# A change to a kernel

A Trainium2 kernel in raw Bass. Each change is traced through the code before it is run; then its result is given, and at the end why.

## The inputs

From the reference program:

~~~python
kernel_name = 'mk_gnn_resnorm_d4_gnn_r32_b4bd69'
~~~

The reference program's inputs, by name, type and shape:

~~~text
x: float32 [50000, 128]
src: int32 [50000]
dst: int32 [50000]
edge_attr_128: float32 [50000, 128]
edge_weight1: float32 [50000, 1]
L0_gnn_W: float32 [128, 128]
L0_gnn_b: float32 [128]
L0_gnn_ln_gamma: float32 [128]
L0_gnn_ln_beta: float32 [128]
L1_gnn_ln_in_g: float32 [128]
L1_gnn_ln_in_b: float32 [128]
L1_gnn_Wq: float32 [3, 128, 256]
L1_gnn_bq: float32 [3, 256]
L1_gnn_Wk: float32 [3, 128, 256]
L1_gnn_bk: float32 [3, 256]
L1_gnn_Wv: float32 [3, 128, 256]
L1_gnn_bv: float32 [3, 256]
L1_gnn_We: float32 [3, 1, 256]
L1_gnn_Wskip: float32 [3, 128, 128]
L1_gnn_bskip: float32 [3, 128]
L1_gnn_ln_g: float32 [3, 128]
L1_gnn_ln_b: float32 [3, 128]
L2_gnn_adj_norm_sp: float32 [1]
L2_gnn_W_l: float32 [128, 128]
L2_gnn_b_l: float32 [128]
L2_gnn_W_r: float32 [128, 128]
L2_gnn_gamma: float32 [128]
L2_gnn_beta: float32 [128]
L3_gnn_Wq: float32 [128, 128]
L3_gnn_bq: float32 [128]
L3_gnn_Wk: float32 [128, 128]
L3_gnn_bk: float32 [128]
L3_gnn_Wv: float32 [128, 128]
L3_gnn_bv: float32 [128]
L3_gnn_We: float32 [128, 128]
L3_gnn_Wskip: float32 [128, 128]
L3_gnn_bskip: float32 [128]
L3_gnn_Wbeta: float32 [384, 1]
L3_gnn_ln_gamma: float32 [128]
L3_gnn_ln_beta: float32 [128]
~~~

## The kernel

This version passes the check below. Parts that the changes do not touch are left out, as marked.

~~~python
from contextlib import ExitStack
import math
import concourse.bass as bass
import concourse.mybir as mybir
import numpy as np
F32 = mybir.dt.float32
BF16 = mybir.dt.bfloat16
F16 = mybir.dt.float16
I32 = mybir.dt.int32
ALU = mybir.AluOpType
ACT = mybir.ActivationFunctionType
AX = mybir.AxisListType
P = 128
D = 128
J = 7
U = 4
SCORE, SHARE = 2, 1
EAHEAD = 5
JN = 7
UB = 8
# ... lines 21 to 41 left out
def wait(eng, sem, value, passed=None):
    if isinstance(value, int) and value <= 0:
        return
    eng.wait_ge(sem, value)
    if passed is not None and not isinstance(value, int):
        eng.sem_inc(passed, 1)
# ... lines 48 to 58 left out
class Span:
    def __init__(self, blocks):
        self.TN, self.NB = blocks, blocks * UB
PIECES = 32
PLACES = 8
def pieces(table, n):
    return table.rearrange("(q r) d -> q r d", q=n)
END_COLS = P // J * J
END_BLOCKS = 4
class Net:
    def __init__(self, nc, args, outs):
# ... lines 70 to 74 left out
        self.NB = self.COLS // J
        self.T = self.NB // U
        self.TN = self.COLS // (JN * UB)
        self.BITS = (self.COLS - 1).bit_length()
        self.early = Span(1)
        self.names = 0
        self.sems = []
    def semaphore(self, what):
        handle = self.nc.alloc_semaphore(self.name(what))
        self.sems.append(handle)
        return handle
    def end_phase(self):
        self.nc.clear_and_free_semaphores(self.sems)
        self.nc.all_engine_barrier()
        self.sems = []
# ... lines 90 to 92 left out
def rows(table, j=JN):
    n = table.shape[0] // P * P
    return table[0:n].rearrange("(p b j) d -> p b (j d)", p=P, j=j)
def wide(col, n):
    return col.to_broadcast([P, n])
class Chunk:
    def __init__(self, k, t, u, lag=0):
        self.t, self.u = t, u + lag
        self.n = t * UB + self.u
        self.there = not isinstance(t, int) or 0 <= self.n < k.NB
    def slot(self, ring):
        return self.u % ring
    def count(self, per, more):
        return self.n * per + more
    def use(self, ring):
        return self.t * (UB // ring) + self.u // ring
def column(k, t, u, lag, j):
    return Chunk(k, t, u, lag + j // J), j % J
class Steps:
# ... lines 112 to 127 left out
    def before_form_without_wait(self, passed):
        if self.shared and not isinstance(self.chunk.t, int):
# ... lines 130 to 133 left out
class Order:
    def __init__(self, eng, sems, passed):
        self.eng, self.sems, self.passed = eng, sems, passed
        self.count, self.now = [0] * len(sems), 0
    def begin(self, turn):
        self.now = turn % len(self.sems)
        if self.count[self.now]:
            self.eng.wait_ge(self.sems[self.now], self.count[self.now])
            self.eng.sem_inc(self.passed, 1)
            self.eng.sem_clear(self.sems[self.now])
        self.count[self.now] = 0
    def put(self, ins):
        ins.then_inc(self.sems[self.now], 1)
        self.count[self.now] += 1
        return self.now, self.count[self.now]
    def land(self, mark):
        self.eng.wait_ge(self.sems[mark[0]], mark[1])
def walk(k, eng, one, lead, drain, cut=None):
    for u in range(-lead, 0):
        one(0, u)
    def body(t):
        for u in range(UB):
            one(t, u)
    turns(eng, k.TN, body, cut)
    for u in range(UB, UB + drain):
        one(k.TN - 1, u)
# ... lines 160 to 251 left out
def setup(k):
    nc, A = k.nc, k.a
    NB, COLS, T = k.NB, k.COLS, k.T
    early = k.early
    with ExitStack() as c:
# ... lines 257 to 262 left out
        slot_i, slot, end, upto = cols("slot_i", I32), cols("slot"), cols("end"), cols("upto")
        a0, a1, count, before = cols("a0"), cols("a1"), cols("count"), cols("before")
# ... lines 265 to 267 left out
        rec = sb("rec", [P, NB, FIELDS, J], I32)
# ... lines 269 to 282 left out
        idx = sb("idx", [P, UB, J], I32)
        got = sb("got", [P, UB, J, D])
# ... lines 285 to 293 left out
        raw_in = sem("raw_in")
        ended, end_turned, end_copied, end_out = [sem(n) for n in ("ended", "end_turned", "end_copied", "end_out")]
        bias_rest, bias_parts = sb("bias_rest", [3, D]), sb("bias_parts", [3, 3, D])
        idx_in = [sem(f"idx_in{u}") for u in range(UB)]
        got_in = [sem(f"got_in{u}") for u in range(UB)]
        put_out = [sem(f"put_out{u}") for u in range(UB)]
# ... lines 300 to 303 left out
        n_ext = k.NR
        ROWS, BASES, TURNED, TABLE, PART = range(1, 6)
        with nc.Block(no_gpsimd_drain=True) as b:
            @b.sync
            def _(sp):
                sp.dma_start(dst_i[:], flat(A["dst"][1 : 1 + n_ext])).then_inc(loaded, 16)
                sp.dma_start(nxt_i[:], flat(A["dst"][2 : 2 + n_ext])).then_inc(loaded, 16)
                sp.dma_start(prv_i[:], flat(A["dst"][0:n_ext])).then_inc(loaded, 16)
# ... lines 312 to 331 stand in the diff
                             rec[:].rearrange("p b f j -> p (b f j)")).then_inc(stored, 16)
                sp.dma_start(k.info.rearrange("(p c) f -> p (c f)", p=P), info[:].rearrange("p c f -> p (c f)")).then_inc(stored, 16)
# ... lines 334 to 341 stand in the diff
                pool.memset(k.ones[:], 1.0).then_inc(pooled, 1)
                pool.memset(k.ones_bf[:], 1.0).then_inc(pooled, 1)
                pool.memset(k.root[:], -0.5).then_inc(pooled, 1)
                pool.memset(k.eps[:, 0:1], PieceNorm.LN_SCALE * EPS).then_inc(pooled, 1)
                pool.memset(k.eps[:, 1:2], PieceNorm.LN_SCALE * EPS / 4).then_inc(pooled, 1)
                pool.memset(upper[:], 1.0).then_inc(pooled, 1)
                pool.memset(lower[:], 1.0).then_inc(pooled, 1)
                pool.wait_ge(pooled, 8)
# ... lines 350 to 362 left out
                    pool.wait_ge(pooled, 10 + n)
                def one(t, u):
                    ch, i = Chunk(early, t, u), u % UB
                    wait(pool, idx_in[i], (ch.use(UB) + 1) * 16, passed)
                    wait(pool, put_out[i], ch.use(UB) * 16, passed)
                    for j in range(J):
                        pool.indirect_dma_start(got[:, i, j, :], None, A["x"],
                                                bass.IndirectOffsetOnAxis(ap=idx[:, i, j : j + 1], axis=0)).then_inc(got_in[i], 16)
# ... lines 371 to 378 stand in the diff
                    ins = act.activation(end_t[0:n, i, :], part_ps[0:n, i * P : (i + 1) * P], ACT.Copy)
                ins.then_inc(end_copied, 1)
                act.wait_ge(end_copied, 1)
                for i in range(END_BLOCKS):
                    a, z = i * END_COLS, min((i + 1) * END_COLS, COLS)
                    for s in range(3):
                        act.dma_start(k.end_rows[a:z, s, :], end_t[0 : z - a, i, :]).then_inc(end_out, 16)
                act.wait_ge(placed, 1)
# ... lines 387 to 400 left out
            def _(dve):
# ... lines 402 to 499 left out
                dve.wait_ge(counted, NB)
# ... lines 501 to 575 left out
                dve.wait_ge(raw_in, 16 * len(k.raw.loads))
# ... lines 577 to 580 left out
            def _(pe):
# ... lines 582 to 599 left out
                def body(t):
                    for u in range(U):
                        blk = t * U + u
                        chunk(blk, u, isinstance(blk, int) and blk == 0, isinstance(blk, int) and blk == NB - 1)
# ... lines 604 to 624 left out
class LogNorm:
    SETS = 1
    def __init__(self, k, c, i):
        sb = lambda n, s, d=F32: c.enter_context(k.nc.sbuf_tensor(k.name(n), s, d))
        self.k = k
        self.raw = sb(f"raw{i}", [P, JN, 6])
# ... lines 631 to 642 left out
    def stats(self, dve, step, c, v):
        i = c.slot(RING)
        step(*[dve.bn_stats(out=self.raw[:, r, :], in_=v[:, r, :]) for r in range(JN)])
        step.before_form_without_wait(self.passed)
        step(*[dve.bn_aggr(out=self.mv[:, r, :], in_=self.raw[:, r, :]) for r in range(JN)])
# ... lines 648 to 680 left out
class PieceNorm:
    LN_SCALE = 2.0 ** (2.0 / 3.0)
    LIFT = 1.5 * 2.0 ** (1.0 / 3.0)
    def __init__(self, k, c, i, halved=False):
# ... lines 685 to 687 left out
        self.raw = sb(f"raw{i}", [P, JN, 6])
# ... lines 689 to 696 left out
    def stats(self, dve, order, v, rows=range(JN), c=None):
        if c is not None and rows[0] == 0:
            wait(dve, self.radicand, c.count(1, 0))
        for r in rows:
            ins = dve.bn_stats(out=self.raw[:, r, :], in_=v[:, r, :])
        if rows[-1] == JN - 1:
            self.taken = order.put(ins)
    def sums(self, dve, order, c):
        order.land(self.taken)
        for r in range(JN):
            ins = dve.bn_aggr(out=self.mv[:, c.slot(RING), r, :], in_=self.raw[:, r, :])
# ... lines 708 to 750 left out
        self.raw = sb(f"raw{i}", [P, JN, 6])
# ... lines 752 to 778 left out
class Flow:
    def __init__(self, k, c, n_in, n_out, n_src, fields=True):
# ... lines 781 to 787 left out
        if n_src:
            self.z = self.ring("z", RING)
            self.xt = c.enter_context(nc.sbuf_tensor(k.name("xt"), [P, 2, n_src, 4 * D], F32))
# ... lines 791 to 801 left out
        self.got = [sem(f"got{u}") for u in range(UB)]
# ... lines 803 to 809 left out
    def wait_rec(self, eng, c):
        eng.wait_ge(self.rec_in[c.slot(UB)], (c.use(UB) + 1) * 16)
    def wait_loaded(self, eng, c):
        eng.wait_ge(self.loaded[c.slot(UB)], (c.use(UB) + 1) * 16 * self.n_loaded)
    def wait_got(self, eng, c):
        eng.wait_ge(self.got[c.slot(UB)], (c.use(UB) + 1) * 16 * JN * self.n_got)
    def wait_stored(self, eng, c):
        wait(eng, self.stored[c.slot(RING)], c.use(RING) * 16 * self.n_out)
    def wait_z(self, dve, c):
        dve.wait_ge(self.z_in, c.count(NG, NG))
    def run(self, ins, gathers, outs, srcs, weights, dve_stages, act_stages, pool_stages, prep=False, pe_stages=(), sp_stages=(),
# ... lines 821 to 830 left out
        with nc.Block(no_gpsimd_drain=True) as b:
            @b.sync
            def _(sp):
                def one(t, u):
                    c = chunk(t, u, LEAD)
                    if c.there:
                        wait(sp, self.finished, c.count(1, 1 - UB), self.passed)
                        if self.fields:
                            sp.dma_start(self.rec[:, c.slot(UB)].rearrange("p f j -> p (f j)"),
                                         k.meta[:, c.n].rearrange("p f j -> p (f j)")).then_inc(self.rec_in[c.slot(UB)], 16)
                        if bring:
                            bring(sp, c)
                        for tile, table in ins:
                            sp.dma_start(tile[:, c.slot(UB)].rearrange("p j d -> p (j d)"),
                                         rows(table)[:, c.n, :]).then_inc(self.loaded[c.slot(UB)], 16)
                    run_stages(sp, sp_stages, t, u)
                    if sp_after and isinstance(t, int) and t == 0 and u in sp_after:
                        sp_after[u](sp)
                    c = chunk(t, u, -DRAIN)
                    if c.there:
                        wait(sp, self.finished, c.count(1, 1), self.passed)
                        for i, table in enumerate(outs):
                            sp.dma_start(rows(table)[:, c.n, :],
                                         self.o[i][:, c.slot(RING)].rearrange("p j d -> p (j d)")).then_inc(self.stored[c.slot(RING)], 16)
                if sp_begin:
                    sp_begin(sp)
                walk(k, sp, one, LEAD, DRAIN, cut)
                for u in range(RING):
                    sp.wait_ge(self.stored[u], k.NB // RING * 16 * len(outs))
# ... lines 860 to 862 left out
            def _(pe):
# ... lines 864 to 887 left out
                def one(t, u):
                    if n_src:
                        for g in range(NG):
                            nxt = chunk(t, u, 1 + (g + 1) // NG)
                            if nxt.there:
                                turn(nxt, (g + 1) % NG)
                            c = chunk(t, u, 1)
                            if c.there:
                                product(c, g)
                    run_stages(pe, pe_stages, t, u)
                if pe_begin:
                    pe_begin(pe)
                walk(k, pe, one, LEAD, DRAIN, cut)
            @b.scalar
            def _(act):
# ... lines 903 to 917 left out
                def one(t, u):
                    half = len(act_stages) // 2
                    for g in range(NG):
                        if n_src:
                            nxt = chunk(t, u, 1 + (g + 1) // NG)
                            if nxt.there:
                                carry_turned(nxt, (g + 1) % NG)
                        run_stages(act, act_stages[:half] if g == 0 else act_stages[half:], t, u)
                        if n_src:
                            c = chunk(t, u, 1)
                            if c.there:
                                carry_product(c, g)
                walk(k, act, one, LEAD, DRAIN, cut)
            @b.gpsimd
            def _(pool):
                def gather(pool, c):
                    i = c.slot(UB)
                    wait(pool, self.rec_in[i], (c.use(UB) + 1) * 16, self.passed)
                    for j in range(J):
                        for tile, table, f in gathers:
                            pool.indirect_dma_start(tile[:, i, j, :], None, table,
                                                    bass.IndirectOffsetOnAxis(ap=self.rec[:, i, f, j : j + 1], axis=0)).then_inc(self.got[i], 16)
                stages = ([(AHEAD, fetch or gather)] if fetch or gathers else []) + list(pool_stages)
                walk(k, pool, lambda t, u: run_stages(pool, stages, t, u), LEAD, DRAIN, cut)
            @b.vector
            def _(dve):
# ... lines 944 to 946 left out
                def one(t, u):
                    for step, (lag, stage) in zip(steps, dve_stages):
                        c = chunk(t, u, lag)
                        if c.there:
                            step.at(c)
                            stage(dve, step, c)
                            step.end()
                walk(k, dve, one, LEAD, DRAIN, cut)
class RowNorm:
    def __init__(self, k, c, i, halved=False):
# ... lines 957 to 959 left out
        self.raw, self.mv = sb(f"row_raw{i}", [P, 6]), sb(f"row_mv{i}", [P, 2])
        self.asked, self.rooted = k.semaphore(f"row_asked{i}"), k.semaphore(f"row_rooted{i}")
    def run(self, dve, step, v, o):
        step(dve.bn_stats(out=self.raw[:], in_=v))
        step(dve.bn_aggr(out=self.mv[:], in_=self.raw[:]))
# ... lines 965 to 977 left out
class Raw:
    def __init__(self, k, c):
        A = k.a
        sb = lambda n, s, d=F32: c.enter_context(k.nc.sbuf_tensor(k.name(n), s, d))
        bc = lambda n: A[n].partition_broadcast(P)
        self.loads = [(k.w_skip[:], A["L0_gnn_W"]), (k.b_skip[:], A["L0_gnn_b"].partition_broadcast(3)),
                      (k.ln_g[:], bc("L0_gnn_ln_gamma")), (k.ln_b[:], bc("L0_gnn_ln_beta"))]
        self.conv = []
        for l in range(k.L):
            w, columns = sb("raw_w", [P, 7 * D]), sb("raw_columns", [P, 2])
            self.conv.append((w, columns))
            for i, n in enumerate(("Wq", "Wk", "Wv")):
                self.loads.append((w[:, 2 * i * D : 2 * (i + 1) * D], A["L1_gnn_" + n][l]))
            self.loads.append((w[:, 6 * D : 7 * D], A["L1_gnn_Wskip"][l]))
            for i, (first, n) in enumerate((("L1_gnn_ln_in_g", "L1_gnn_ln_g"), ("L1_gnn_ln_in_b", "L1_gnn_ln_b"))):
                self.loads.append((columns[:, i : i + 1], (A[first] if l == 0 else A[n][l - 1]).unsqueeze(1)))
        self.sage, self.sage_b = sb("raw_sage", [P, 2, D]), sb("raw_sage_b", [3, D])
        self.loads += [(self.sage[:, 0, :], A["L2_gnn_W_l"]), (self.sage[:, 1, :], A["L2_gnn_W_r"]),
# ... lines 996 to 1000 left out
        self.loads += [(kv[:, 0:D], A["L3_gnn_Wk"]), (ee[:, 0:D], A["L3_gnn_We"]), (q, A["L3_gnn_Wq"]), (own[:, 0:D], A["L3_gnn_Wskip"]),
                       (self.angle_v[:, 0, :], A["L3_gnn_Wv"]), (self.angle_v[:, 1, :], A["L3_gnn_We"])]
        for i, n in enumerate(("bq", "bk", "bv", "bskip")):
            self.loads.append((self.angle_b[:, i, :], A["L3_gnn_" + n].partition_broadcast(3)))
        for i in range(3):
            self.loads.append((self.angle_gate[:, i, :],
# ... lines 1007 to 1011 left out
class Prepare:
    def __init__(self, k, c, banks, rooms):
# ... lines 1014 to 1028 left out
        self.rows = [scratch(2, [1, 9 * D]) for l in range(L)]
# ... lines 1030 to 1036 left out
    def tensor(self, pe):
# ... lines 1038 to 1040 left out
        def products(l):
            own_v, q_b, p_k, _ = self.sets[l % 2]
            w, columns = k.raw.conv[l]
            b = self.rows[l]
# ... lines 1045 to 1066 left out
            for h in range(2):
                v = q_b[0:3, 2 * D : 3 * D]
                pe.matmul(v, columns[:, 1:2].to_broadcast([P, 3]), part(2, h), start=h == 0, stop=False)
# ... lines 1070 to 1083 left out
        for i in range(2):
            ins = pe.transpose(self.sets[1][0][:, i * D : (i + 1) * D], k.raw.sage[:, i, :], k.ident[:])
        ins.then_inc(self.turned, 1)
        pe.wait_ge(self.prepared, 1)
    def vector(self, dve):
        k, raw = self.k, self.k.raw
        step = Chain(dve, self.done)
        step(dve.memset(self.minus[:], -1.0))
        for l in range(k.L):
            columns = raw.conv[l][1]
            step(dve.tensor_scalar(self.only[:, l, :], k.spread[:], columns[:, 0:1], None, ALU.mult))
            step(dve.tensor_copy(self.spread[:, l, :], self.only[:, l, :]))
            step(dve.tensor_copy(self.spread[:, l, 0:1], columns[:, 1:2]))
# ... lines 1097 to 1112 left out
        split_in_three(step, dve, raw.sage_b, self.rest, self.parts, self.sage_b[:, 0, :], k.ident)
# ... lines 1114 to 1118 left out
    def gates(self, dve, step):
        k, raw, tmp = self.k, self.k.raw, self.tmp
        wb, b4, full = raw.angle_gate, raw.angle_b, self.full
        heads = lambda ap, w: ap.rearrange("p (h w) -> p h w", h=H_A, w=w)
        kv, ee, _, own = angle_parts(raw.angle)
# ... lines 1124 to 1129 left out
        with_gate(heads(kv[:, D:], V_A), raw.angle_v[:, 0, :], P)
        with_gate(heads(ee[:, D:], V_A), raw.angle_v[:, 1, :], P)
# ... lines 1132 to 1141 left out
    def bring(self, sp):
        A = self.k.a
        for l, b in enumerate(self.rows):
# ... lines 1145 to 1148 left out
    def put_away(self, sp):
# ... lines 1150 to 1152 left out
        pairs += [(k.sage_w, self.sage[:]), (k.sage_b, self.sage_b[:].rearrange("p r d -> p (r d)")),
                  (k.angle_w, k.raw.angle[:]), (k.angle_b, self.angle_b[:])]
# ... lines 1155 to 1158 left out
def gcn(k):
    nc, A = k.nc, k.a
    bc = lambda n: A[n].partition_broadcast(P)
    with ExitStack() as c:
# ... lines 1163 to 1172 left out
        put_out = [sem(f"put_out{u}") for u in range(RING)]
# ... lines 1174 to 1176 left out
        plain = lambda c: not isinstance(c.n, int) or c.n < k.early.NB
        def bring(sp, c):
            if plain(c):
                sp.dma_start(xs[:, c.slot(UB)], rows(k.xsrc)[:, c.n, :].rearrange("p (j d) -> p j d", j=J)).then_inc(xs_in[c.slot(UB)], 16)
            if isinstance(c.n, int) and c.n < PLACES:
                with nc.allow_non_contiguous_dma(reason="two words beside each row"):
                    sp.dma_start(pieces(k.x_info, PLACES)[c.n, :, D : D + 2], pieces(k.info.bitcast(F32), PLACES)[c.n]).then_inc(k.x_placed, 16)
        def fetch(pool, c):
# ... lines 1185 to 1191 stand in the diff
                source = bass.IndirectOffsetOnAxis(ap=n.rec[:, i, SRC, j : j + 1], axis=0)
                pool.indirect_dma_start(own[:, i, j, :], None, A["x"], mine).then_inc(n.got[i], 16)
                if plain(c):
                    pool.indirect_dma_start(where[:, i, j, :], None, k.info.bitcast(F32), source).then_inc(n.got[i], 16)
                else:
                    pool.indirect_dma_start(both[:, i, j, :], None, k.x_info, source).then_inc(n.got[i], 16)
        def weigh(act, c):
            i = c.slot(UB)
            if plain(c):
                act.wait_ge(xs_in[i], (c.use(UB) + 1) * 16)
# ... lines 1202 to 1204 left out
            wait(act, put_out[c.slot(RING)], c.use(RING) * 16)
# ... lines 1206 to 1220 left out
        def keep(sp, c):
            wait(sp, edged, c.count(1, 1), n.passed)
            sp.dma_start(rows(k.runs)[:, c.n, :], R(run, c).rearrange("p j d -> p (j d)")).then_inc(put_out[c.slot(RING)], 16)
            with nc.allow_non_contiguous_dma(reason="one of two words"):
                sp.dma_start(k.meta[:, c.n, SRC, :], where[:, c.slot(UB), :, 0].bitcast(I32)).then_inc(src_out[c.slot(UB)], 16)
        def kept(sp):
            for u in range(RING):
                sp.wait_ge(put_out[u], k.NB // RING * 16)
            for u in range(UB):
                sp.wait_ge(src_out[u], k.TN * 16)
# ... lines 1231 to 1240 left out
        def apply_second(act, c):
            n.wait_stored(act, c)
            act.wait_ge(src_out[c.slot(UB)], (c.use(UB) + 1) * 16)
# ... lines 1244 to 1314 left out
class Coef:
    def __init__(self, sb, H, small=1.0):
        self.H, self.small = H, small
        self.A = sb("cA", [P, 2, H, J + 1])
# ... lines 1319 to 1325 left out
        self.h = sb("ch", [P, H, J])
# ... lines 1327 to 1440 left out
def conv(k, l, table, out):
# ... lines 1442 to 1445 left out
    with ExitStack() as c:
# ... lines 1447 to 1470 left out
        got_in = [sem(f"got_in{u}") for u in range(UB)]
# ... lines 1472 to 1525 left out
        also = sb("also", [P, D])
        mt, zf, ef = [sb(x, [P, D]) for x in ("mt", "zf", "ef")]
        of = mt
# ... lines 1529 to 1535 left out
        with nc.Block(no_gpsimd_drain=True) as b:
            @b.sync
            def _(sp):
# ... lines 1539 to 1542 left out
                def one(t, u):
# ... lines 1544 to 1551 left out
                    if c.there:
# ... lines 1553 to 1556 left out
                        for a, z_ in ((0, 2), (3, 6)):
                            sp.dma_start(xd[:, c.slot(UB), a:z_, :].rearrange("p j d -> p (j d)"),
                                         rows(table)[:, c.n, a * D : z_ * D]).then_inc(xd_in[c.slot(UB)], 16)
                    c = Chunk(k, t, u, 2)
                    if c.there:
                        wait(sp, turned, c.count(J, 1 + J), passed)
                        sp.dma_start(flat(own[:, c.slot(2)]), rows(table)[:, c.n, :]).then_inc(own_in[c.slot(2)], 16)
# ... lines 1564 to 1570 left out
                    if c.there:
                        wait(sp, state_done, c.count(J, J), passed)
                        sp.dma_start(rows(k.states)[:, c.n, :], st[:, c.slot(RING)].rearrange("p j x -> p (j x)")).then_inc(kept[c.slot(RING)], 16)
                    c = Chunk(k, t, u, -STORE)
                    if c.there:
                        wait(sp, finished, c.count(1, 1), passed)
                        sp.dma_start(rows(out)[:, c.n, :], flat(o[:, c.slot(RING)])).then_inc(stored[c.slot(RING)], 16)
                walk(k, sp, one, EAHEAD, STORE, 1)
                for u in range(RING):
                    sp.wait_ge(kept[u], k.NB // RING * 16)
                    sp.wait_ge(stored[u], k.NB // RING * 16 + 16)
            @b.gpsimd
            def _(pool):
                def one(t, u):
                    c, c8, i = Chunk(k, t, u), Chunk(k, t, u, ADD), u % UB
                    if c.there:
                        wait(pool, rec_in[i], (c.use(UB) + 1) * 16, passed)
                    for j in range(J):
                        if last and j == 6 and c8.there:
                            wait(pool, lined, c8.count(1, 1), passed)
                            pool.dma_start(flat(y2[:, c8.slot(RING)]), rows(k.res)[:, c8.n, :], accum_op=ALU.add).then_inc(added[c8.slot(RING)], 16)
                        if not c.there:
                            continue
                        if shift and j == 6:
                            if isinstance(t, int) and t == 0 and u == 0:
                                pool.wait_ge(beta_in, 16 * J)
                            pool.dma_start(rows(k.res)[:, c.n, :], flat(beta), accum_op=ALU.add).then_inc(shifted, 16)
                        wait(pool, scored, c.count(J, j + 1 - 3 * J), passed)
                        pool.indirect_dma_start(xs[:, i, j, 0:D], None, table,
                                                bass.IndirectOffsetOnAxis(ap=rec[:, i, SRC, j : j + 1], axis=0)).then_inc(got_in[i], 16)
                        if j in targets:
                            pool.indirect_dma_start(xd[:, i, j, :], None, table,
                                                    bass.IndirectOffsetOnAxis(ap=rec[:, i, PLACE, j : j + 1], axis=0)).then_inc(got_in[i], 16)
                walk(k, pool, one, 0, -ADD if last else 0, 1)
                pool.wait_ge(turned, k.NB * J)
# ... lines 1606 to 1609 left out
                for u in range(RING):
                    pool.wait_ge(kept[u], k.NB // RING * 16)
# ... lines 1612 to 1618 left out
                for u in range(RING):
                    pool.wait_ge(stored[u], k.NB // RING * 16 + 16)
# ... lines 1621 to 1623 left out
                if shift:
                    pool.wait_ge(shifted, 16 * k.NB)
            @b.tensor
            def _(pe):
                def turn(c, i):
# ... lines 1629 to 1633 left out
                    if own_i == 0 and own_c.there:
                        pe.wait_ge(own_in[own_c.slot(2)], (own_c.use(2) + 1) * 16)
# ... lines 1636 to 1657 left out
                def value(c, j):
                    g = group_of(j)
                    a, z_ = GROUPS[g]
                    if j == a:
                        if g == 0:
                            pe.wait_ge(end_rows_in[c.slot(RING)], (c.use(RING) + 1) * 16 * NG)
# ... lines 1664 to 1672 left out
                def one(t, u):
                    for j in range(J):
                        for shift, step in ((1, turn), (0, product)):
                            c, i = column(k, t, u, SCORE, j + shift)
                            step(c, i)
                        for shift, step in ((-1, turn_state), (-2, value)):
                            c, i = column(k, t, u, 0, j + shift)
                            if c.there:
                                step(c, i)
# ... lines 1682 to 1684 left out
                pe.wait_ge(scored, k.NB * J)
# ... lines 1686 to 1688 left out
                pe.wait_ge(z_done, k.NB * NG)
# ... lines 1690 to 1696 left out
            def _(act):
# ... lines 1698 to 1706 left out
                def weigh(c, j):
                    r = c.slot(RING)
                    if j == 0:
                        act.wait_ge(shares, c.count(1, 1))
                        wait(act, kept[r], c.use(RING) * 16)
# ... lines 1712 to 1730 left out
                def one(t, u):
                    mid, c0, c1, c3, c5, c6 = [Chunk(k, t, u, lag) for lag in (SHARE, 0, -1, -3, -5, -6)]
                    for j in range(J):
# ... lines 1734 to 1744 left out
                        if j >= 3 and c3.there:
                            target = y2[:, c3.slot(RING)] if last else o[:, c3.slot(RING)]
                            if j == 3 and not last:
                                wait(act, stored[c3.slot(RING)], c3.use(RING) * 16 + 16)
# ... lines 1749 to 1754 left out
                        if last and c6.there and j < 3:
                            if j == 0:
                                wait(act, stored[c6.slot(RING)], c6.use(RING) * 16 + 16)
# ... lines 1758 to 1768 left out
            def _(dve):
# ... lines 1770 to 1782 left out
                def weight(c):
                    i = c.slot(UB)
                    dve.wait_ge(got_in[i], (c.use(UB) + 1) * GOT)
# ... lines 1786 to 1799 left out
                def fill(n, c):
                    i = c.slot(UB)
                    if n == 0:
                        wait(dve, got_in[i], (c.use(UB) + 1) * GOT, passed)
                        wait(dve, xd_in[i], (c.use(UB) + 1) * 32, passed)
# ... lines 1805 to 1839 left out
                def stats(c, rows):
                    if rows[0] in (GROUPS[0][0], GROUPS[1][0]):
                        dve.wait_ge(resid, c.count(NG, group_of(rows[0]) + 1))
# ... lines 1843 to 1847 left out
                def beside(c):
                    r = c.slot(RING)
                    wait(dve, kept[r], c.use(RING) * 16)
                    dve.tensor_copy(st[:, r, :, 2 * D : 2 * D + H], co.m[:, :, 1:].rearrange("p h j -> p j h"))
                    at["beside"] = order.put(dve.tensor_copy(st[:, r, :, 2 * D + H : KEPT], co.z[:, :, 1:].rearrange("p h j -> p j h")))
                def one(t, u):
                    ahead, mid, c, c1, c2, c3, c4, c5 = [Chunk(k, t, u, lag) for lag in (SCORE, SHARE, 0, -1, -2, -3, -4, -5)]
                    early = Chunk(k, t, u, SCORE + 1)
# ... lines 1856 to 1858 left out
                    for j in range(J):
# ... lines 1860 to 1889 left out
                        if last and c5.there and j in (1, 2):
                            if j == 1:
                                dve.wait_ge(added[c5.slot(RING)], (c5.use(RING) + 1) * 16)
# ... lines 1893 to 1920 left out
def sage(k):
    nc, A = k.nc, k.a
    table, out = k.tab[0], k.tab[1]
    with ExitStack() as c:
# ... lines 1925 to 1940 left out
        put_out = [sem(f"put_out{u}") for u in range(RING)]
# ... lines 1942 to 1945 left out
        def edges(dve, step, c):
# ... lines 1947 to 1949 left out
            wait(dve, put_out[r], c.use(RING) * 16)
# ... lines 1951 to 1957 left out
        def keep(sp, c):
            wait(sp, edged, c.count(1, 1), n.passed)
            sp.dma_start(rows(k.runs)[:, c.n, :], R(run, c).rearrange("p j d -> p (j d)")).then_inc(put_out[c.slot(RING)], 16)
        def kept(sp):
            for u in range(RING):
                sp.wait_ge(put_out[u], k.NB // RING * 16)
# ... lines 1964 to 2105 left out
def batch_norm(k):
    nc = k.nc
    with ExitStack() as c:
# ... lines 2109 to 2130 left out
        with nc.Block(no_gpsimd_drain=True) as b:
            @b.sync
            def _(sp):
                def one(t, u):
                    c = Chunk(k, t, u, LEAD)
                    if c.there:
                        i = c.slot(UB)
                        wait(sp, held, c.count(1, 1 - UB), passed)
                        sp.dma_start(flat(x0[:, i]), block(k.tab[1], c)).then_inc(loaded[i], 16)
                        sp.dma_start(flat(x1[:, i]), block(k.tab[0], c)).then_inc(loaded[i], 16)
                        sp.dma_start(mask[:, i, :], k.inner[:, k.NB - 1 - c.n, :]).then_inc(loaded[i], 16)
                    c = Chunk(k, t, u, -2)
                    if c.there:
                        r = c.slot(RING)
                        wait(sp, norm.applied, c.count(1, 1), passed)
                        sp.dma_start(block(k.res, c), flat(o[:, r])).then_inc(stored[r], 16)
                        wait(sp, held, c.count(1, 1), passed)
                        sp.dma_start(block(held_rows, c), flat(h[:, r])).then_inc(held_out[r], 16)
                walk(k, sp, one, LEAD, 2, 1)
                for u in range(RING):
                    sp.wait_ge(stored[u], k.NB // RING * 16)
                    sp.wait_ge(held_out[u], k.NB // RING * 16)
            @b.tensor
            def _(pe):
                def turn(c, g):
                    a, z = GROUPS[g]
                    if g == 0:
                        pe.wait_ge(loaded[c.slot(UB)], (c.use(UB) + 1) * 48)
# ... lines 2159 to 2171 left out
                def one(t, u):
                    for g in range(NG):
                        nxt = Chunk(k, t, u, (g + 1) // NG)
                        if nxt.there:
                            turn(nxt, (g + 1) % NG)
                        c = Chunk(k, t, u)
                        if c.there:
                            total(c, g)
                walk(k, pe, one, 1, 0, 1)
            @b.scalar
            def _(act):
# ... lines 2183 to 2189 left out
                def one(t, u):
                    for g in range(NG):
                        nxt = Chunk(k, t, u, (g + 1) // NG)
                        if nxt.there:
                            carry(nxt, (g + 1) % NG)
                    c = Chunk(k, t, u, -1)
                    if c.there:
                        wait(act, stored[c.slot(RING)], c.use(RING) * 16)
                        wait(act, h_in, c.count(1, 1 - RING))
                        norm.apply(act, c, row(c), o[:, c.slot(RING)])
                walk(k, act, one, 1, 1, 1)
            @b.gpsimd
            def _(pool):
# ... lines 2203 to 2206 left out
                def one(t, u):
                    c = Chunk(k, t, u)
                    if c.there:
                        norm.root(pool, c)
                    c = Chunk(k, t, u, -1)
                    if c.there:
                        r = c.slot(RING)
                        pool.wait_ge(norm.applied, c.count(1, 1))
                        wait(pool, held, c.count(1, 2 - RING))
                        wait(pool, held_out[r], c.use(RING) * 16, passed)
                        pool.tensor_copy(h[:, r], o[:, r]).then_inc(h_in, 1)
# ... lines 2218 to 2228 left out
                def one(t, u):
                    c = Chunk(k, t, u)
                    if c.there:
                        stats.at(c)
                        dve.wait_ge(made, c.count(NG, NG))
                        norm.stats(dve, stats, c, row(c))
                        stats.end()
                    c = Chunk(k, t, u, -2)
                    if c.there:
                        r = c.slot(RING)
                        hold.at(c)
                        wait(dve, h_in, c.count(1, 1), passed)
                        for j in reversed(range(J)):
                            behind = h[:, r, j + 1, :] if j + 1 < J else h[:, (r - 1) % RING, 0, :]
                            hold(dve.copy_predicated(h[:, r, j, :], wide(mask[:, c.slot(UB), j : j + 1], D), behind))
                        dve.nop().then_inc(held, 1)
                        hold.end()
                walk(k, dve, one, 0, 2, 1)
def angle(k):
    nc, A = k.nc, k.a
    H, W, V = H_A, W_A, V_A
    table = k.res
    with ExitStack() as c:
# ... lines 2252 to 2275 left out
        rec_in, got_in, own_in, edge_in = ring("rec_in", UB), ring("got_in", RING), ring("own_in", UB), ring("edge_in", RING)
        kept, put_out = ring("kept", UB), ring("put_out", RING)
# ... lines 2278 to 2292 left out
        with nc.Block(no_gpsimd_drain=True) as b:
            @b.sync
            def _(sp):
                def one(t, u):
                    c = Chunk(k, t, u, EAHEAD)
                    if c.there:
                        wait(sp, gated, c.count(1, 1 - UB), passed)
                        sp.dma_start(rec[:, c.slot(UB)].rearrange("p f j -> p (f j)"),
                                     k.meta[:, c.n].rearrange("p f j -> p (f j)")).then_inc(rec_in[c.slot(UB)], 16)
                    c = Chunk(k, t, u, 3)
                    if c.there:
                        wait(sp, turned, c.count(J, (1 - RING) * J), passed)
                        sp.dma_start(flat(edge[:, c.slot(RING)]), rows(A["edge"])[:, c.n, :]).then_inc(edge_in[c.slot(RING)], 16)
                        sp.dma_start(flat(xd[:, c.slot(RING)]), rows(k.runs)[:, c.n, :]).then_inc(edge_in[c.slot(RING)], 16)
                        wait(sp, resid, c.count(1, 1 - UB), passed)
                        sp.dma_start(flat(own[:, c.slot(UB)]), rows(table)[:, c.n, :]).then_inc(own_in[c.slot(UB)], 16)
                    c = Chunk(k, t, u)
                    if c.there:
                        wait(sp, state_done, c.count(1, 1), passed)
                        sp.dma_start(rows(k.angles)[:, c.n, :], flat(st[:, c.slot(UB)])).then_inc(kept[c.slot(UB)], 16)
                    c = Chunk(k, t, u, -4)
                    if c.there:
                        wait(sp, put_out[c.slot(RING)], c.use(RING) * 16 * J, passed)
                        sp.dma_start(nodes[:, c.slot(RING)], k.meta[:, c.n, NODE, :]).then_inc(node_in[c.slot(RING)], 16)
# ... lines 2317 to 2319 left out
                for u in range(UB):
                    sp.wait_ge(kept[u], k.TN * 16)
            @b.gpsimd
            def _(pool):
                def one(t, u):
                    c = Chunk(k, t, u, AHEAD)
                    i, r = c.slot(UB), c.slot(RING)
                    if c.there:
                        wait(pool, rec_in[i], (c.use(UB) + 1) * 16, passed)
                    done = Chunk(k, t, u, -6)
                    if done.there:
                        wait(pool, node_in[done.slot(RING)], (done.use(RING) + 1) * 16, passed)
                        wait(pool, second.applied, done.count(1, 1), passed)
                    for j in range(J):
                        if c.there:
                            wait(pool, turned, c.count(J, j + 1 - 2 * J), passed)
                            pool.indirect_dma_start(xs[:, r, j, :], None, table,
                                                    bass.IndirectOffsetOnAxis(ap=rec[:, i, SRC, j : j + 1], axis=0)).then_inc(got_in[r], 16)
                        if done.there:
                            pool.indirect_dma_start(k.out, bass.IndirectOffsetOnAxis(ap=nodes[:, done.slot(RING), j : j + 1], axis=0),
                                                    o[:, done.slot(RING), j, :], None).then_inc(put_out[done.slot(RING)], 16)
                walk(k, pool, one, AHEAD, 6, 1)
                for u in range(RING):
                    pool.wait_ge(put_out[u], k.NB // RING * 16 * J)
            @b.tensor
            def _(pe):
                def turn(c, j):
                    i, r = c.slot(UB), c.slot(RING)
                    if j == 0:
                        pe.wait_ge(got_in[r], (c.use(RING) + 1) * 16 * J)
                        pe.wait_ge(edge_in[c.slot(RING)], (c.use(RING) + 1) * 32)
                        pe.wait_ge(own_in[i], (c.use(UB) + 1) * 16)
# ... lines 2352 to 2355 left out
                def product(c, j):
# ... lines 2357 to 2362 left out
                    src, dst_, att, mine = [xt[:, two(c, j), s * D : (s + 1) * D] for s in range(4)]
                    pe.matmul(m[:, D:QKV], src, w_kv[:], start=False, stop=False)
# ... lines 2365 to 2367 left out
                def one(t, u):
                    for j in range(J):
                        for shift, step in ((1, turn), (0, product)):
                            c, i = column(k, t, u, SCORE, j + shift)
                            if c.there:
                                step(c, i)
                pe.wait_ge(w_in, 16 * len(w_loads))
                walk(k, pe, one, SCORE + 1, 0, 1)
            @b.scalar
            def _(act):
# ... lines 2378 to 2382 left out
                def values(c, j):
                    r = c.slot(UB)
                    if j == 0:
                        wait(act, mixed, c.count(1, 1 - UB))
                        wait(act, kept[r], c.use(UB) * 16)
# ... lines 2388 to 2391 left out
                def one(t, u):
                    mid, c1, c2, c3, c4, c5 = [Chunk(k, t, u, lag) for lag in (SHARE, -1, -2, -3, -4, -5)]
                    for j in range(J):
# ... lines 2395 to 2411 left out
                        if j >= 4 and c5.there:
                            if j == 4:
                                act.wait_ge(node_in[c5.slot(RING)], (c5.use(RING) + 1) * 16)
# ... lines 2415 to 2425 left out
                walk(k, act, one, SCORE + 1, 5, 1)
            @b.vector
            def _(dve):
# ... lines 2429 to 2490 left out
                def mix(c):
# ... lines 2492 to 2495 left out
                    for i in range(J + 1):
# ... lines 2497 to 2503 left out
                        if i > 0:
# ... lines 2505 to 2508 left out
                            ins = dve.bn_stats(out=first.raw[:, i - 1, :], in_=v[:, i - 1, :])
                    first.taken = order.put(ins)
                def affine(n, c):
# ... lines 2512 to 2519 left out
                    elif n == 2:
                        dve.wait_ge(own_in[c.slot(UB)], (c.use(UB) + 1) * 16)
# ... lines 2522 to 2530 left out
                def one(t, u):
                    ahead, mid, c, c1, c2, c3, c4, c5 = [Chunk(k, t, u, lag) for lag in (SCORE, SHARE, 0, -1, -2, -3, -4, -5)]
                    order.begin(u)
                    if ahead.there:
                        dve.wait_ge(rec_in[ahead.slot(UB)], (ahead.use(UB) + 1) * 16)
# ... lines 2536 to 2592 left out
                walk(k, dve, one, SCORE, 5, 1)
# ... lines 2594 to 2600 left out
        mt, zf, mf, of, gf = sb("mt", [P, D]), sb("zf", [P, D + 1]), sb("mf", [P, D]), sb("of", [P, D]), sb("gf", [P, 2])
# ... lines 2602 to 2627 left out
        with nc.Block(no_gpsimd_drain=True) as b:
# ... lines 2629 to 2641 left out
            def _(dve):
# ... lines 2643 to 2653 left out
                step(dve.scalar_tensor_tensor(of[:], zf[:, 0:D], gf[:, 1:2], mf[:], ALU.mult, ALU.add))
                norms[0].run(dve, step, of[:], of[:])
                step(dve.tensor_tensor(of[:], of[:], k.ln_g[:], ALU.mult))
                step(dve.tensor_tensor(of[:], of[:], k.ln_b[:], ALU.add))
                step(dve.scalar_tensor_tensor(of[:], of[:], 0.0, mine[:], ALU.max, ALU.add))
                norms[1].run(dve, step, of[:], of[:])
                dve.nop().then_inc(f_out, 1)
            @b.gpsimd
            def _(pool):
                for norm_ in norms:
                    norm_.root(pool)
                pool.wait_ge(f_out, 1)
                pool.indirect_dma_start(k.out, bass.IndirectOffsetOnAxis(ap=k.head_out[:], axis=0), of[:], None,
                                        bounds_check=k.NR - 1, oob_is_err=False).then_inc(f_put, 16)
                pool.wait_ge(f_put, 16)
def build(nc, args, out, n_nodes):
    args["n_nodes"] = n_nodes
    k = Net(nc, args, out)
# ... lines 2672 to 2678 stand in the diff
    k.runs = dram("runs", [k.NR, D])
    k.states = dram("states", [k.NR, KEPT])
    k.info = dram("info", [k.NR, 2], I32)
    k.share = dram("share", [k.NR, 1])
    k.inner = dram("inner", [P, k.NB, J], I32)
    k.angles = dram("angles", [k.NR, KEPT_A])
    k.L = args["L1_gnn_Wq"].shape[0]
    k.conv_w = [dram(f"conv_w{l}", [P, CONV_W]) for l in range(k.L)]
# ... lines 2687 to 2690 left out
    k.meta = dram("meta", [P, k.NB, FIELDS, J], I32)
    with ExitStack() as c:
# ... lines 2693 to 2701 left out
        k.w_all = sb("w_all", [P, CONV_W])
        k.w_qk, k.w_own = k.w_all[:, 0 : 2 * X1], k.w_all[:, 2 * X1 : 2 * X1 + 2 * D]
        k.w_val = k.w_all[:, 2 * X1 + 2 * D : CONV_W].rearrange("p (h d) -> p h d", h=2)
        k.spread = sb("spread", [P, P])
        k.w_skip, k.b_skip = k.w_own[:, 0:D], k.w_val[0:3, 0, :]
        k.bn = k.w_qk[:, 0 : 2 * D].rearrange("p (a d) -> p a d", a=2)
        k.ones_bf = sb("ones_bf", [3, P], BF16)
        with ExitStack() as raw:
# ... lines 2710 to 2716 stand in the diff
        for l in range(k.L):
            conv(k, l, src, dst)
            k.end_phase()
            src, dst = dst, src
        sage(k)
        k.end_phase()
        batch_norm(k)
        k.end_phase()
        angle(k)
        k.end_phase()
_ORDER = {"x": "x", "src": "src", "dst": "dst", "edge_attr_128": "edge", "edge_weight1": "weight"}
def kernel(**inputs):
# ... lines 2729 to 2736 left out
    for name, a in inputs.items():
# ... lines 2738 to 2740 left out
        if name in ("x", "edge_attr_128", "edge_weight1", "src"):
# ... lines 2742 to 2750 left out
~~~

## The check

Each version is built for the chip and then run in the instruction-level simulator with its race detector on. The run must end, and the outputs must be finite and agree with the reference within bounds. A version can fail by a data race, a semaphore race, a deadlock, NaN or inf, wrong values, a read of memory that it has not written, or a refusal by the build. The simulator fills memory that was never written with NaN and refuses most reads of bytes that still belong to an earlier tile.

## Change 1, to the kernel above

~~~diff
--- before.py
+++ after.py
@@ -312,20 +312,18 @@
                 sp.dma_start(src_i[:], flat(A["src"])).then_inc(loaded, 16)
                 sp.dma_start(w_in[:], A["weight"].rearrange("(p c) o -> p (c o)", p=P)).then_inc(loaded, 16)
                 src = A["src"].rearrange("(p b j) -> p b j", p=P, j=J)
-                def one(t, u):
-                    if isinstance(t, int) and t == 0 and u == UB - 1:
-                        with nc.allow_non_contiguous_dma(reason="columns of gains"):
-                            for tile, ap in k.raw.loads:
-                                sp.dma_start(tile, ap).then_inc(raw_in, 16)
-                    ch = Chunk(early, t, u, EAHEAD)
-                    if ch.there:
-                        wait(sp, got_in[ch.slot(UB)], ch.use(UB) * 16 * J)
-                        sp.dma_start(idx[:, ch.slot(UB), :], src[:, ch.n, :]).then_inc(idx_in[ch.slot(UB)], 16)
-                    ch = Chunk(early, t, u)
-                    if ch.there:
-                        wait(sp, got_in[ch.slot(UB)], (ch.use(UB) + 1) * 16 * J)
-                        sp.dma_start(rows(k.xsrc)[:, ch.n, :], got[:, ch.slot(UB)].rearrange("p j d -> p (j d)")).then_inc(put_out[ch.slot(UB)], 16)
-                walk(early, sp, one, EAHEAD, 0)
+                for u in range(early.NB):
+                    sp.dma_start(idx[:, u, :], src[:, u, :]).then_inc(idx_in[u], 16)
+                with nc.allow_non_contiguous_dma(reason="columns of gains"):
+                    for tile, ap in k.raw.loads:
+                        sp.dma_start(tile, ap).then_inc(raw_in, 16)
+                for q in range(PIECES):
+                    wait(sp, k.x_copied[q % 2], q // 2 * 16)
+                    sp.dma_start(pieces(k.x_info, PIECES)[q, :, 0:D], pieces(A["x"], PIECES)[q]).then_inc(k.x_copied[q % 2], 16)
+                    if q % 3 == 2 and q // 3 < early.NB:
+                        u = q // 3
+                        sp.wait_ge(got_in[u], 16 * J)
+                        sp.dma_start(rows(k.xsrc)[:, u, :], got[:, u].rearrange("p j d -> p (j d)")).then_inc(put_out[u], 16)
                 sp.wait_ge(raw_in, 16 * len(k.raw.loads))
                 sp.wait_ge(made, 1)
                 sp.dma_start(k.meta.rearrange("p b f j -> p (b f j)"),
@@ -334,8 +332,8 @@
                 sp.dma_start(k.share.rearrange("(p c) f -> p (c f)", p=P), share[:]).then_inc(stored, 16)
                 sp.dma_start(k.inner.rearrange("p b j -> p (b j)"), inner[:]).then_inc(stored, 16)
                 sp.wait_ge(stored, 64)
-                for u in range(UB):
-                    sp.wait_ge(put_out[u], early.TN * 16)
+                for u in range(early.NB):
+                    sp.wait_ge(put_out[u], 16)
             @b.gpsimd
             def _(pool):
                 pool.memset(k.ident[:], 0.0).then_inc(pooled, 1)
@@ -371,8 +369,6 @@
                 walk(early, pool, one, 0, 0)
             @b.scalar
             def _(act):
-                for q in range(PIECES):
-                    act.dma_start(pieces(k.x_info, PIECES)[q, :, 0:D], pieces(A["x"], PIECES)[q]).then_inc(k.x_copied, 16)
                 act.wait_ge(end_turned, 1)
                 for i in range(END_BLOCKS):
                     n = min(END_COLS, COLS - i * END_COLS)
@@ -1185,7 +1181,8 @@
             i = c.slot(UB)
             wait(pool, n.rec_in[i], (c.use(UB) + 1) * 16, n.passed)
             if not plain(c) and c.n == k.early.NB:
-                pool.wait_ge(k.x_copied, PIECES * 16)
+                for half in k.x_copied:
+                    pool.wait_ge(half, PIECES // 2 * 16)
                 pool.wait_ge(k.x_placed, PLACES * 16)
             for j in range(J):
                 mine = bass.IndirectOffsetOnAxis(ap=n.rec[:, i, NODE, j : j + 1], axis=0)
@@ -2672,7 +2669,7 @@
     k.N = n_nodes
     dram = lambda n, s, d=F32: nc.dram_tensor(n, s, d, kind="Internal").ap()
     k.xsrc = dram("xsrc", [k.NR, D])
-    k.x_copied, k.x_placed = nc.alloc_semaphore("x_copied"), nc.alloc_semaphore("x_placed")
+    k.x_copied, k.x_placed = [nc.alloc_semaphore(f"x_copied{i}") for i in range(2)], nc.alloc_semaphore("x_placed")
     k.x_info = dram("x_info", [k.NR, D + 2])
     k.tab = [dram("tab0", [k.NR, D]), dram("tab1", [k.NR, D])]
     k.res = dram("res", [k.NR, D])
@@ -2710,7 +2707,7 @@
             k.raw = Raw(k, raw)
             setup(k)
             k.end_phase()
-            k.sems += [k.x_copied, k.x_placed]
+            k.sems += [*k.x_copied, k.x_placed]
             gcn(k)
             k.end_phase()
         src, dst = k.tab[1], k.tab[0]
~~~

### Trace

1. The hunks in order.
 - Hunk 1, setup's SP queue: the walk over `one` becomes 8 loads into `idx[:, u, :]` (`idx_in[u]`), then all `raw.loads` (`raw_in`), then 32 copies into `k.x_info` on two semaphores, with 8 stores of `got` to `xsrc` (`put_out[u]`) mixed in.
 - Hunk 2: the closing waits become `put_out[u]` at 16.
 - Hunk 3: the 32 copies leave the ACT queue.
 - Hunk 4, gcn's `fetch`: one wait at 512 becomes two at `PIECES // 2 * 16`.
 - Hunk 5: `k.x_copied` becomes a list of two handles.
 - Hunk 6: both handles are spread into `k.sems`.

2. The idx loads. `early = Span(1)` gives TN = 1 and NB = 8. The loop runs u = 0..7, each into its own slot of `idx` [P, 8, 7], from `src[:, u, :]`, and raises `idx_in[u]` to 16. Pool waits `idx_in[i]` at `(ch.use(UB) + 1) * 16`. With t = 0 and u < 8, use is 0 and the wait is 16. The old code had n = u for the same slots, so values match for u = 0, 4 and 7. Each slot is written once, so the removed `wait(sp, got_in[...], ch.use(UB) * 16 * J)` had the value 0 and protected nothing.

3. The raw loads move earlier. Could an older writer or reader of those tiles lose its order? The old SP had passed `got_in[0]` to `got_in[6]` before issuing them; this is the only wait that the move drops. Through it the loads followed Pool's setup memsets. The printed memsets write `ident`, `ones`, `ones_bf`, `root`, `eps`, `upper` and `lower`. Destinations in the printed loads are slices of `w_all`, `ln_g`, `ln_b`, `raw_w`, `raw_columns` and the sage and angle tiles. The printed lists are disjoint. Lines 350 to 362 of Pool and 996 to 1000 of Raw are left out, so a memset there cannot be checked. The consumer still waits: `dve.wait_ge(raw_in, 16 * len(k.raw.loads))`, and SP repeats it. The loads use the same `allow_non_contiguous_dma` scope as before.

4. The copy loop. q = 0 and 1 give value 0, and `wait` returns at once. q = 2 waits half 0 at 16, which only piece 0 can supply. q = 3 waits half 1 at 16. At q = 16 the wait is half 0 at 128, after pieces 0, 2, ..., 14. At q = 30 and 31 the waits are 240 on each half, and the final counts are 256.
 Can partial increments of a later piece meet one of these waits? The Trainium skill's DMA page warns that two DMAs in flight on one semaphore can fill a count early. Here piece q is issued on its half only after piece q - 2 has reached its full 16, so at most one DMA is in flight per half. The warned case does not arise, and the two pieces in flight write different rows of `x_info`.

5. The interleaved stores. `q % 3 == 2` holds at q = 2, 5, ..., 29, giving u = 0..9, and `q // 3 < 8` cuts u = 8 and 9. So u = 0..7 are all stored, the last at q = 23. Each store waits `got_in[u]` at 112, which is exactly seven gathers of 16 from Pool, all of them needed. The rows are `rows(k.xsrc)[:, u, :]`, as in the old chunk n = u. Each store brings its own `put_out[u]` to 16, and the end loop waits for all eight. In the old code `early.TN * 16` is also 16, so the counts agree.

6. Is there a cycle between SP and Pool? Store u waits for gathers, which wait for `idx_in[u]`; all idx loads are issued before any copy or store. Pool's `put_out` wait has value `use * 16`, which is 0 for the single turn. The copies depend only on earlier copies. DVE's wait on `raw_in` is fed by loads issued before the first blocking wait. SP reaches `made` after these, and no printed wait of Pool, DVE or ACT needs a store that SP issues later. The chain runs one way.

7. ACT loses its copies. Its printed start is `act.wait_ge(end_turned, 1)`, and it then carries `end_t` and stores `end_rows`. Nothing in those lines reads `x_info` or waits on `x_copied`. SP's next neighbours, the loads of dst, src and weight, write separate tiles under `loaded`. A copy on SP instead of ACT is a plain same-dtype DRAM to DRAM DMA, and the DMA page lists both as HWDGE issuers. The slice `[q, :, 0:D]` is contiguous in its last dimension.

8. The phase boundary. No wait in setup names the full counts of pieces 30 and 31. `end_phase` clears `k.sems`, to which both x_copied handles are added only after that call, so their counts survive. In gcn, Pool waits for both halves at 256 before the first chunk that is not plain (c.n == 8) gathers from `k.x_info`. The total across halves is 512, the old amount. The `bring` writes touch columns D to D + 2, disjoint from 0:D, and are covered by `x_placed`.

9. The clear of the two halves. `[*k.x_copied, k.x_placed]` hands plain handles to `clear_and_free_semaphores`, not a nested list. SP's waits on the halves precede setup's barrier; Pool's precede the end of gcn's Block, as for the old single handle. Every increment has landed, since Pool waits the full 256. A list comprehension with names `x_copied0` and `x_copied1` adds one semaphore. The left-out lines prevent a full count of the semaphores, but the growth is one.

10. The earlier contents of `xsrc`. Does gcn read it before it is written? `bring` reads only plain chunks, which in integer form are 0..7, and SP waits `put_out[0..7]` before leaving setup. That closes it.

11. Weighing. No printed line gives a fault. The riskiest access is the gather from `x_info` in gcn; the two waits at 256 close it, and one piece per half in flight keeps the intermediate waits exact. The remaining doubt is the earlier raw loads beside left-out memsets, and the semaphore budget. The forecast is a pass.

Verdict before the run: it passes the check (chance of passing: 88 in 100).

### Result

The version passed the check.

## Why change 1 passed

A near version failed with a semaphore race:

~~~text
SemaphoreRace: SP (I-106) waits for semaphore $100 x_copied >= 16, which can be met by SP (I-103) (incremented it to 16) and also by SP (I-104) (incremented it to 32): on hardware the wait may pass after either.
~~~

From that version to this one:

~~~diff
--- before.py
+++ after.py
@@ -319,6 +319,6 @@
                         sp.dma_start(tile, ap).then_inc(raw_in, 16)
                 for q in range(PIECES):
-                    wait(sp, k.x_copied, (q - 1) * 16)
-                    sp.dma_start(pieces(k.x_info, PIECES)[q, :, 0:D], pieces(A["x"], PIECES)[q]).then_inc(k.x_copied, 16)
+                    wait(sp, k.x_copied[q % 2], q // 2 * 16)
+                    sp.dma_start(pieces(k.x_info, PIECES)[q, :, 0:D], pieces(A["x"], PIECES)[q]).then_inc(k.x_copied[q % 2], 16)
                     if q % 3 == 2 and q // 3 < early.NB:
                         u = q // 3
@@ -1182,5 +1182,6 @@
             wait(pool, n.rec_in[i], (c.use(UB) + 1) * 16, n.passed)
             if not plain(c) and c.n == k.early.NB:
-                pool.wait_ge(k.x_copied, PIECES * 16)
+                for half in k.x_copied:
+                    pool.wait_ge(half, PIECES // 2 * 16)
                 pool.wait_ge(k.x_placed, PLACES * 16)
             for j in range(J):
@@ -2669,5 +2670,5 @@
     dram = lambda n, s, d=F32: nc.dram_tensor(n, s, d, kind="Internal").ap()
     k.xsrc = dram("xsrc", [k.NR, D])
-    k.x_copied, k.x_placed = nc.alloc_semaphore("x_copied"), nc.alloc_semaphore("x_placed")
+    k.x_copied, k.x_placed = [nc.alloc_semaphore(f"x_copied{i}") for i in range(2)], nc.alloc_semaphore("x_placed")
     k.x_info = dram("x_info", [k.NR, D + 2])
     k.tab = [dram("tab0", [k.NR, D]), dram("tab1", [k.NR, D])]
@@ -2707,5 +2708,5 @@
             setup(k)
             k.end_phase()
-            k.sems += [k.x_copied, k.x_placed]
+            k.sems += [*k.x_copied, k.x_placed]
             gcn(k)
             k.end_phase()
~~~

The place most likely to break is the throttle on the 32 copies into `k.x_info`, now issued from SP while earlier ones are still in flight. The rule is on the skill's DMA page and in the message: a wait that counts only the earlier of two DMAs in flight on one semaphore can be met by the later one's increments.

The near version kept one semaphore and waited `(q - 1) * 16`. Pieces 0 and 1 wait for nothing, so both are in flight when q = 2 waits for 16. The message fits: I-103 and I-104 raise `x_copied` to 16 and 32, and I-106 waits for 16. These are likely pieces 0 and 1 and the wait of q = 2.

Here `wait(sp, k.x_copied[q % 2], q // 2 * 16)` stands before each copy. Piece q is issued only when its half holds the full count of piece q - 2, so each half has one DMA in flight and each wait one set of increments that can meet it. Two copies still overlap, one per half. In `fetch`, each half is awaited at `PIECES // 2 * 16` = 256, its total.

The kernel before the change put all 32 on one semaphore without intermediate waits; only the total of 512 was awaited, which needs every increment.

The trace in hindsight. The forecast was right. Step 4 decided it: at most one DMA in flight per half, with 16 at q = 2, 128 at q = 16 and 240 at q = 30 and 31, all of which recount correctly.

Step 3 holds in "this is the only wait that the move drops": the removed `ch.use(UB) * 16 * J` had the value 0, for which `wait` returns without emitting anything, and the `xsrc` stores of chunks 0 to 6 that the old SP issued first are not waits.

Step 6 is too narrow in "The copies depend only on earlier copies": in SP's queue the copies from q = 3 on also stand behind `sp.wait_ge(got_in[u], 16 * J)`. Of SP's work, the gathers that meet those waits need only the idx loads, which are issued before, so there is still no cycle.

Steps 3 and 9 left doubts on unprinted lines (Pool memsets, the semaphore count); the pass settles both for the simulator and the build. The chip was not run.

To carry over. When a stream of DMAs is throttled by intermediate semaphore waits, check that every increment that such a wait does not count is ordered after the wait or after the increments that it counts; at most one DMA in flight per semaphore is enough for this, and a wait for the full total needs no such split.
